# A change to a kernel

A Trainium2 kernel in raw Bass. Each change is traced through the code before it is run; then its result is given, and at the end why.

## The inputs

From the reference program:

~~~python
kernel_name = 'mk_lm_tower_d1_tok_ids1024_r4_3b31d1'
~~~

The reference program's inputs, by name, type and shape:

~~~text
x: int32 [8, 512]
L0_tok_W: float32 [50257, 256]
L0_attn_WQ_w: float32 [256, 256]
L0_attn_WQ_b: float32 [256]
L0_attn_WK_w: float32 [256, 256]
L0_attn_WK_b: float32 [256]
L0_attn_WV_w: float32 [256, 256]
L0_attn_WV_b: float32 [256]
L0_attn_Wo_w: float32 [256, 256]
L0_attn_Wo_b: float32 [256]
L0_ffn_router_w: float32 [256, 8]
L0_ffn_w1: float32 [8, 256, 256]
L0_ffn_w2: float32 [8, 256, 256]
L0_ffn_shared_gate_up: float32 [256, 512]
L0_ffn_shared_down: float32 [256, 256]
L0_ffn_shared_gate_w: float32 [256, 1]
~~~

## The kernel

This version passes the check below. Parts that the changes do not touch are left out, as marked.

~~~python
from contextlib import ExitStack
import concourse.bass as bass
from concourse import mybir
F32 = mybir.dt.float32
F32R = mybir.dt.float32r
BF16 = mybir.dt.bfloat16
I32 = mybir.dt.int32
U32 = mybir.dt.uint32
ALU = mybir.AluOpType
ACT = mybir.ActivationFunctionType
AX = mybir.AxisListType
P = 128
NB, T, D = 8, 512, 256
H, DK = 16, 16
E, F = 8, 256
TB, DC = T // P, D // P
HH = 4
HG = H // HH
CH = E + 1
STEPS = 12
LOOP_FIRST = 2
HALF = DK // 2
TERMS_Q = (0, 0, 1, 0, 2, 1)
TERMS_K = (0, 1, 0, 2, 0, 1)
NT = len(TERMS_Q)
KS = NT * DK
KM = KS + 3
LOADS = 2 * NT * 16
EPS = 1e-5
NEG = -3.0e38
SCALE = 1.0 / DK ** 0.5
MAX_FILLS = ((3,), (2,), (0, 1))
NF = HH * len(MAX_FILLS)
ROUND_KEYS = ((0,), (1,), (2, 3))
NR = len(ROUND_KEYS)
MOE_LAST = 4 * CH + 1
def max_fills(i):
    if i >= 8:
        return []
    return [3 * (i // 2) + 2] if i % 2 else [3 * (i // 2), 3 * (i // 2) + 1]
def moe_step(s, i):
    return (-2, STEPS * 3 + i - 3) if s == 0 else (-1, STEPS * (s - 1) + i - 3)
# ... lines 43 to 69 left out
class Round:
    def __init__(self, t, fixed=None):
        self.t = t
        n = t if fixed is None else fixed
        self.n = n
        self.nxt = 0 <= n + 1 < NB
        self.att = 0 <= n < NB
        self.epi = 0 <= n - 1 < NB
        self.tail = 0 <= n - 2 < NB
        self.has = {1: self.nxt, 0: self.att, -1: self.epi, -2: self.tail}
    def count(self, per, d, k):
        if isinstance(self.t, int):
            return min(max((self.t + d) * per + k, 0), NB * per)
        assert (LOOP_FIRST + d) * per + k > 0
        return self.t * per + (d * per + k)
    def held(self, eng, per, d, k):
        value = self.count(per, d, k)
        return value if isinstance(value, int) else eng.snap(eng.to_reg(value))
def lm_block_kernel(nc, x, table, pe, cos, sin2, wqkv, bqkv, wo, bo, wr, w1, w2, wgu, wdn, out, loop):
    ctx = ExitStack()
    with ctx:
        def sb(name, shape, dt=F32):
            return ctx.enter_context(nc.sbuf_tensor(name, shape, dt))
        def bank(name, n=1):
            return ctx.enter_context(nc.psum_tensor(name, [P, n, 512], F32))
        def sem(name):
            return ctx.enter_context(nc.semaphore(name))
        parts_dram = nc.dram_tensor("qk_parts", (3, 4, P, T), BF16, kind="Internal").ap()
        base_dram = nc.dram_tensor("pe_plus_bias", (T, D), F32, kind="Internal").ap()
# ... lines 99 to 115 left out
        h_in = sb("h_in", [P, TB, D])
# ... lines 117 to 124 left out
        rstd = sb("rstd", [P, TB])
        a_h, a_l = sb("a_h", [P, DC, T], F32R), sb("a_l", [P, DC, T], F32R)
        x2_h, x2_l = sb("x2_h", [P, DC, T], F32R), sb("x2_l", [P, DC, T], F32R)
        hid = sb("hid", [P, 2, T])
        cb = sb("cb", [P, 2, T])
        parts = sb("parts", [P, 3, 4, 2 * P], BF16)
        q_terms = sb("q_terms", [P, HG, HH, T], BF16)
# ... lines 132 to 160 left out
        bank_y = bank("bank_y", 2)
# ... lines 162 to 169 left out
        s_xt = sem("s_xt"); s_xh = sem("s_xh"); s_xl = sem("s_xl")
        s_qkv = sem("s_qkv"); s_qk = sem("s_qk"); s_vn = sem("s_vn"); s_v = sem("s_v")
        s_rc = sem("s_rc"); s_rs = sem("s_rs"); s_rot = sem("s_rot")
        s_qt = sem("s_qt"); s_ph = sem("s_ph"); s_pr = sem("s_pr"); s_pm = sem("s_pm"); s_pl = sem("s_pl")
        s_pw = sem("s_pw"); s_terms = [sem(f"s_terms{g}") for g in range(HG)]
        s_mf = sem("s_mf"); s_mr = sem("s_mr"); s_mc = sem("s_mc"); s_mt = sem("s_mt"); s_me = sem("s_me")
        s_mrow = [sem(f"s_mrow{g}") for g in range(HG)]
        s_sf = sem("s_sf"); s_exp = sem("s_exp"); s_mask = sem("s_mask"); s_pv = sem("s_pv")
# ... lines 178 to 185 left out
        READ = {"plain": (s_mr, HG * NF), "router": (s_lg, 3), "heads": (s_on, HG), "weights": (s_ce, 1),
                "spread": (s_cb, CH), "maxima": (s_me, HG)}
        USES = ring_uses()
        def ring_bank(use):
            return USES.index(use) % 2
# ... lines 191 to 204 left out
        def rounds(eng, body):
            for n in range(-1, LOOP_FIRST):
                body(Round(n))
            if loop:
                with eng.Fori(LOOP_FIRST, NB - 1) as t:
                    body(Round(t, fixed=3))
            else:
                for n in range(2, NB - 1):
                    body(Round(n))
            for n in (NB - 1, NB, NB + 1):
                body(Round(n))
        def seq(ap, r, d):
            if isinstance(r.t, int):
                return ap[r.t + d:r.t + d + 1]
            return ap[bass.ds(r.t + d, 1)]
        def weight_pieces():
            cut = []
            def rows(w):
                return w.rearrange("(c p) n -> p c n", p=P)
            for c in range(DC):
                cut.append((rows(wqkv)[:, c, 0:512], wqkv_h[:, c, 0:512], wqkv_l[:, c, 0:512], 512))
            cut.append((rows(wqkv)[:, :, 512:768], wqkv_h[:, :, 512:768], wqkv_l[:, :, 512:768], 512))
            cut.append((rows(wo), wo_h[:], wo_l[:], 512))
            cut.append((rows(wr), wr_h[:], wr_l[:], DC * (E + 2)))
            for c in range(DC):
                cut.append((rows(wgu)[:, c, :], wgu_h[:, c, :], wgu_l[:, c, :], 512))
            cut.append((rows(wdn), wdn_h[:], wdn_l[:], 512))
            for e in range(E):
                cut.append((rows(w1[e]), w1_h[:, :, e, :], w1_l[:, :, e, :], 512))
                cut.append((rows(w2[e]), w2_h[:, :, e, :], w2_l[:, :, e, :], 512))
            return cut
        def stage(n, width):
            flat = h1[:].rearrange("p k d -> p (k d)")[:, 512 * (n % 2):512 * (n % 2) + width]
            return flat if width == 512 and weight_shape(n) == 1 else flat.rearrange("p (c n) -> p c n", c=DC)
        def weight_shape(n):
            return 1 if len(weight_pieces()[n][1].shape) == 2 else 2
        block = ctx.enter_context(nc.Block())
        @block.sync
        def _(sp):
# ... lines 244 to 255 left out
            sp.wait_ge(s_cd, 48)
            def body(r):
                if r.nxt:
                    x_read, x2_read = r.held(sp, 1, 1, 0), r.held(sp, 1, -2, 1)
                    sp.wait_ge(s_xt, x_read)
                    sp.wait_ge(s_x2t, x2_read)
                    sp.dma_start(h_in[:], pe.rearrange("(k p) d -> p k d", p=P)).then_inc(s_tab, 16)
                    sp.wait_ge(s_gat, r.count(64, 1, 0))
                    sp.dma_start(idx[:], seq(x, r, 1).rearrange("a p k -> (a p) k")).then_inc(s_idx, 16)
                if r.att:
                    load_terms(r, 0, 3)
                if r.tail:
                    sp.wait_ge(s_fin, r.count(1, -2, 1))
                    sp.dma_start(seq(out, r, -2).rearrange("a (k p) d -> p (a k) d", p=P), o_tok[:]).then_inc(s_out, 16)
                if r.att:
                    load_maxima(r, 0, 1)
                if r.nxt:
                    for half in range(2):
                        sp.wait_ge(s_pl, r.count(TB, 1, 2 * half + 2))
                        sp.wait_ge(s_pm, r.count(TB, 1, 2 * half + 2))
                        sp.wait_ge(s_ph, r.count(TB, 1, 2 * half + 2))
                        sp.wait_ge(s_terms[3], r.count(LOADS, 0, LOADS))
                        sp.dma_start(parts_dram[:, :, :, half * 2 * P:(half + 1) * 2 * P].rearrange("a c p t -> p (a c) t"),
                                     parts[:].rearrange("p a c t -> p (a c) t")).then_inc(s_pw, 16)
                    load_terms(r, 1, 0)
                if r.att:
                    load_maxima(r, 0, 2)
                if r.nxt:
                    load_terms(r, 1, 1)
                if r.att:
                    sp.wait_ge(s_h1, r.count(1, 0, 0))
                    sp.dma_start(res[:], base_dram.rearrange("(k p) d -> p k d", p=P)).then_inc(s_tabr, 16)
                    sp.wait_ge(s_gatr, r.count(64, 0, 0))
                    sp.dma_start(idx_res[:], seq(x, r, 0).rearrange("a p k -> (a p) k")).then_inc(s_idxr, 16)
                    load_maxima(r, 0, 3)
                if r.nxt:
                    load_terms(r, 1, 2)
                    load_maxima(r, 1, 0)
            def load_maxima(r, d, g):
                turned, scored = r.held(sp, HG, d, g + 1), r.held(sp, HG * STEPS, d - 1, STEPS * (g + 1))
                sp.wait_ge(s_me, turned)
                sp.wait_ge(s_sf, scored)
                for a in range(3):
                    sp.dma_start(q_terms[KS + a:KS + a + 1, g, :, :], max_rows[HH * a:HH * (a + 1), :]).then_inc(s_mrow[g], 16)
            def load_terms(r, d, g):
                stored, scored = r.held(sp, 32, d, 32), r.held(sp, HG * STEPS, d - 1, STEPS * (g + 1))
                sp.wait_ge(s_pw, stored)
                sp.wait_ge(s_sf, scored)
                rows = slice((g % 2) * 64, (g % 2) * 64 + 64)
                for j in range(NT):
                    for c, terms, dst in ((0, TERMS_Q, q_terms), (2, TERMS_K, k_terms)):
                        sp.dma_start(dst[DK * j:DK * (j + 1), g, :, :],
                                     parts_dram[terms[j], c + g // 2, rows, :].rearrange("(h i) t -> i h t", i=DK))\
                            .then_inc(s_terms[g], 16)
            rounds(sp, body)
            sp.wait_ge(s_out, 16 * NB)
        @block.tensor
        def _(pe_eng):
            t_eng = pe_eng
            def product(dst, lh, ll, rh, rl, first, last):
                t_eng.matmul(dst, lh, rh, start=first, stop=False, skip_group_check=True)
                t_eng.matmul(dst, lh, rl, start=False, stop=False, skip_group_check=True)
                return t_eng.matmul(dst, ll, rh, start=False, stop=last, skip_group_check=True)
            def plain_scores(r, d, g, f):
                head = f // len(MAX_FILLS)
                use = ("plain", d, NF * g + f)
                t_eng.wait_ge(s_terms[g], r.count(LOADS, d, LOADS))
                t_eng.wait_ge(*ring_free(r, use))
                off = 0
                for qb in MAX_FILLS[f % len(MAX_FILLS)]:
                    last = t_eng.matmul(ring[:, ring_bank(use), off:off + (qb + 1) * P], q_terms[0:KS, g, head, qb * P:(qb + 1) * P],
                                        k_terms[0:KS, g, head, 0:(qb + 1) * P], start=True, stop=True)
                    off += (qb + 1) * P
                last.then_inc(s_mf, 1)
            def scores(r, g, i):
                t_eng.wait_ge(s_mrow[g], r.count(48, 0, 48))
                t_eng.wait_ge(s_exp, r.count(HG * STEPS, 0, STEPS * g + i))
                off = 0
                for kb in ROUND_KEYS[i // HH]:
                    n = T - kb * P
                    last = t_eng.matmul(bank_s[:, 0, off:off + n], k_terms[0:KM, g, i % HH, kb * P:(kb + 1) * P],
                                        q_terms[0:KM, g, i % HH, kb * P:T], start=True, stop=True)
                    off += n
                last.then_inc(s_sf, 1)
            def probs_v(r, d, g, rd):
                t_eng.wait_ge(s_mask, r.count(HG * STEPS, d, STEPS * g + HH * rd + HH))
                t_eng.wait_ge(s_exp, r.count(HG * STEPS, d, STEPS * g + HH * rd + HH))
                t_eng.wait_ge(s_v, r.count(1, d, 1))
                if rd == 0:
# ... lines 345 to 355 left out
            def turn(dst, src, last_sem):
                for c in range(DC):
                    for k in range(TB):
                        last = t_eng.transpose(dst[:, c, k * P:(k + 1) * P], src[:, k, c * P:(c + 1) * P], ident[:])
                last.then_inc(last_sem, 1)
            def qkv(r, k):
                n = TB
                t_eng.wait_ge(s_xh, r.count(2, 1, 2))
                t_eng.wait_ge(s_xl, r.count(2, 1, 2))
                if r.n < 0:
                    t_eng.wait_ge(s_wl, 3)
                t_eng.wait_ge(s_h1, r.count(1, -1, 1))
                t_eng.wait_ge(s_gx, r.count(2 * CH, -2, 2 * CH))
                t_eng.wait_ge(s_qk, r.count(n, 1, k))
                t_eng.wait_ge(s_vn, r.count(n, 1, k))
                for b, cols in ((0, slice(0, 512)), (1, slice(512, 768))):
                    dst = bank_fg[:, b, 0:cols.stop - cols.start]
                    for c in range(DC):
                        rows = slice(k * P, (k + 1) * P)
                        last = product(dst, a_h[:, c, rows], a_l[:, c, rows], wqkv_h[:, c, cols], wqkv_l[:, c, cols],
                                       c == 0, c == DC - 1)
                last.then_inc(s_qkv, 1)
            def turn_qk(r, k):
                if k >= 2:
                    t_eng.wait_ge(s_pr, r.count(TB, 1, k - 1))
                    t_eng.wait_ge(s_ph, r.count(TB, 1, k - 1))
                else:
                    t_eng.wait_ge(s_x2h, r.count(2, -1, 2))
                    t_eng.wait_ge(s_x2l, r.count(2, -1, 2))
                    t_eng.wait_ge(s_xh, r.count(2, 1, 2))
                    t_eng.wait_ge(s_xl, r.count(2, 1, 2))
                t_eng.wait_ge(s_rot, r.count(TB, 1, k + 1))
                for c in range(4):
                    last = t_eng.transpose(bank_y[:, k % 2, c * P:(c + 1) * P], cb[:, 0, c * P:(c + 1) * P], ident[:])
                last.then_inc(s_qt, 1)
            def experts(r, d, m, part):
                c, k = m // 4, m % 4
# ... lines 393 to 421 left out
                if k % 2 == 1:
                    cc, half = (c - 1, 1) if k == 1 else (c, 0)
                    if 0 <= cc < CH:
                        i = 2 * cc + half
                        if part == 0:
                            t_eng.wait_ge(s_gl, r.count(2 * CH, d, i + 1))
                        if part == 0 and i == 0:
                            t_eng.wait_ge(s_pr, r.count(TB, d + 2, TB))
                            t_eng.wait_ge(s_ph, r.count(TB, d + 2, TB))
                        dd = part
                        cols = slice(dd * P, dd * P + P)
# ... lines 433 to 439 left out
            def spread_weights(r, d, c):
                t_eng.wait_ge(s_ce, r.count(1, d, 1))
                t_eng.wait_ge(*ring_free(r, ("spread", d, c)))
                t_eng.matmul(ring[:, ring_bank(("spread", d, c)), :], spread[:, (c + CH - 1) % CH, :], cw_rows[:], start=True, stop=True)\
                    .then_inc(s_sp, 1)
            def body(r):
                for s in range(4):
                    for i in range(STEPS):
# ... lines 448 to 507 left out
                        if s == 0 and i == 8 and r.nxt:
                            t_eng.wait_ge(s_n1, r.count(N_OPS, 1, N_OPS))
                            t_eng.wait_ge(s_fin, r.count(1, -2, 1))
                            t_eng.wait_ge(s_pr, r.count(TB, 0, TB))
                            t_eng.wait_ge(s_ph, r.count(TB, 0, TB))
                            t_eng.wait_ge(s_x2h, r.count(2, -2, 2))
                            turn(bank_y, h_in, s_xt)
                        if s == 0 and i == 10 and r.nxt:
                            qkv(r, 0)
                        if s == 0 and i == 11 and r.epi:
                            t_eng.wait_ge(s_n2, r.count(N_OPS, -1, N_OPS))
                            t_eng.wait_ge(s_xh, r.count(2, 1, 2))
                            t_eng.wait_ge(s_xl, r.count(2, 1, 2))
                            t_eng.wait_ge(s_fin, r.count(1, -2, 1))
                            t_eng.wait_ge(s_pr, r.count(TB, 0, TB))
                            t_eng.wait_ge(s_ph, r.count(TB, 0, TB))
                            turn(bank_y, h_in, s_x2t)
                        if s == 1 and i < TB and r.nxt:
                            turn_qk(r, i)
                            if i + 1 < TB:
                                qkv(r, i + 1)
                        if s == 1 and i == 1 and r.epi:
                            t_eng.wait_ge(s_x2h, r.count(2, -1, 2))
                            t_eng.wait_ge(s_x2l, r.count(2, -1, 2))
                            if r.n <= 1:
# ... lines 533 to 550 left out
        def _(act):
            def split_weight(n):
                _, hi, _, width = weight_pieces()[n]
                if n < FIRST_PIECES:
                    act.wait_ge(s_wd[n % 2], 16 * (n // 2 + 1))
                else:
                    act.wait_ge(s_we[n % 2], 16 * ((n - FIRST_PIECES) // 2 + 1))
                nc.scalar.activation(hi, stage(n, width), ACT.Copy).then_inc(s_wh, 1)
            for n in range(FIRST_PIECES):
                split_weight(n)
# ... lines 561 to 574 left out
            def experts_high(r, d, m):
                c, k = m // 4, m % 4
                cc, half = (c, 0) if k == 2 else (c - 1, 1)
                if k % 2 == 0 and 0 <= cc < CH:
                    i = 2 * cc + half
                    act.wait_ge(s_g, r.count(2 * CH, d, i + 1))
                    act.wait_ge(s_dn, r.count(2 * CH, d, i - 1))
                    if i < 2:
                        act.wait_ge(s_qkv, r.count(TB, d + 2, TB))
                    if i < 2:
                        act.wait_ge(s_op, r.count(1, d, 1))
                    nc.scalar.activation(a_h[:, half, :], hid[:, half, :], ACT.Copy).then_inc(s_gh, 1)
            def weights_out(r, d, c):
                act.wait_ge(s_sp, r.count(CH, d, c + 1))
                if c >= 2:
                    act.wait_ge(s_g, r.count(2 * CH, d, 2 * (c - 1)))
                if c < 2:
                    act.wait_ge(s_qt, r.count(TB, d + 2, TB))
                if c < 2:
                    act.wait_ge(s_pl, r.count(TB, d + 2, TB))
                if c < 2:
                    act.wait_ge(s_g, r.count(2 * CH, d - 1, 2 * CH))
                nc.scalar.activation(cb[:, c % 2, :], ring[:, ring_bank(("spread", d, c)), :], ACT.Copy).then_inc(s_cb, 1)
            def high(src, dst, sem_out):
                for c in range(DC):
                    nc.scalar.activation(dst[:, c, :], src[:, c, :], ACT.Copy).then_inc(sem_out, 1)
            def body(r):
                for s in range(4):
                    for i in range(STEPS):
# ... lines 604 to 610 left out
                        if r.att:
                            buf, rd = (probs1 if i // HH == 1 else probs0), i // HH
                            g3 = NR * s
                            free = {0: g3, 1: g3 - 1, 2: g3 + 1}[rd]
                            act.wait_ge(s_sf, r.count(HG * STEPS, 0, STEPS * s + i + 1))
                            act.wait_ge(s_pv, r.count(HG * NR, 0, free))
                            n = T if rd == 0 else 3 * P
# ... lines 618 to 621 left out
                        if i == 0 and r.has[hd]:
                            act.wait_ge(s_pv, r.count(HG * NR, hd, NR * (hg + 1)))
                            act.wait_ge(s_ot, r.count(HG, hd, hg))
                            nc.scalar.activation(heads_t[:], bank_o[:, 0, :], ACT.Copy).then_inc(s_oe, 1)
                        pd = 1 if s == 3 else 0
                        if i == 9 and r.has[pd]:
# ... lines 628 to 630 left out
                            turned = ring[:, ring_bank(("maxima", pd, g)), :].bitcast(BF16)
                            nc.scalar.activation(max_rows[:], turned[0:3 * HH, 0:T], ACT.Copy).then_inc(s_me, 1)
                        if s == 0 and i == 5 and r.tail:
                            act.wait_ge(s_dn, r.count(2 * CH, -2, 2 * CH))
# ... lines 635 to 656 left out
                        if s == 1 and i == 4 and r.epi:
                            act.wait_ge(s_ct, r.count(1, -1, 1))
                            act.wait_ge(s_sp, r.count(CH, -2, CH))
                            turned = ring[:, ring_bank(("weights", -1, 0)), :].bitcast(BF16)
                            nc.scalar.activation(cw_rows[:], turned[:, 0:T], ACT.Copy).then_inc(s_ce, 1)
                        if s == 1 and i < TB and r.nxt:
                            k = i
                            cols = slice((k % 2) * P, (k % 2 + 1) * P)
                            act.wait_ge(s_qt, r.count(TB, 1, k + 1))
                            if k % 2 == 0:
                                act.wait_ge(s_pw, r.count(32, 1, 16 * (k // 2)))
                            nc.scalar.activation(parts[:, 0, :, cols], bank_y[:, k % 2, :].rearrange("p (c t) -> p c t", c=4),
                                                 ACT.Copy).then_inc(s_ph, 1)
                            act.wait_ge(s_pr, r.count(TB, 1, k + 1))
                            nc.scalar.activation(parts[:, 1, :, cols], cb[:, 1, :].rearrange("p (c t) -> p c t", c=4),
                                                 ACT.Copy).then_inc(s_pm, 1)
                        n = FIRST_PIECES + STEPS * (s - 1) + i
                        if r.n == 0 and FIRST_PIECES <= n + 1 < len(weight_pieces()):
                            src, _, _, width = weight_pieces()[n + 1]
# ... lines 676 to 682 left out
        def _(dve):
# ... lines 684 to 696 left out
            def low_weight(n):
                _, hi, lo, width = weight_pieces()[n]
                dve.wait_ge(s_wh, n + 1)
                v.tensor_tensor(lo, stage(n, width), hi.bitcast(F32), ALU.subtract).then_inc(s_wl, 1)
            for n in range(FIRST_PIECES):
                low_weight(n)
            def statistics(r, d, src, chain):
                for k in range(TB):
                    last = v.bn_stats(stats[:, k, :], src[:, k, :])
                last.then_inc(chain, 1)
                summed = r.held(dve, N_OPS, d, 1)
                dve.wait_ge(go, 1)
                dve.wait_ge(chain, summed)
                for k in range(TB):
                    last = v.bn_aggr(mv[:, k, :], stats[:, k, :])
                last.then_inc(chain, 1)
                dve.wait_ge(chain, r.count(N_OPS, d, 2))
                v.tensor_scalar(var_eps[:], mv[:, :, 1], EPS, None, ALU.add).then_inc(chain, 1)
            def normalise(src, chain):
                for k in range(TB):
                    last = v.tensor_scalar(h_in[:, k, :], src[:, k, :], mv[:, k, 0:1], rstd[:, k:k + 1], ALU.subtract, ALU.mult)
                last.then_inc(chain, 1)
            def low(r, d, src, hi, lo, filled, sem_out):
                for c in range(DC):
                    dve.wait_ge(filled, r.count(2, d, c + 1))
                    v.tensor_tensor(lo[:, c, :], src[:, c, :], hi[:, c, :].bitcast(F32), ALU.subtract).then_inc(sem_out, 1)
            def maxima(r, d, g, f):
                filled = r.held(dve, HG * NF, d, NF * g + f + 1)
                dve.wait_ge(go, 1)
                dve.wait_ge(s_mf, filled)
                b, off = ring_bank(("plain", d, NF * g + f)), 0
                for qb in MAX_FILLS[f % len(MAX_FILLS)]:
                    n = (qb + 1) * P
                    last = v.tensor_tensor_reduce(ring[:, b, off:off + n], ring[:, b, off:off + n], causal[:, T - n:T], 1.0, NEG,
                                                  ALU.add, ALU.max, row_max[:, qb, f // len(MAX_FILLS):f // len(MAX_FILLS) + 1])
                    off += n
                last.then_inc(s_mr, 1)
            def experts(r, d, m):
# ... lines 735 to 750 left out
                if k % 2 == 0 and 0 <= cc < CH:
                    i = 2 * cc + half
                    dve.wait_ge(s_gh, r.count(2 * CH, d, i + 1))
                    v.tensor_tensor(a_l[:, half, :], hid[:, half, :], a_h[:, half, :].bitcast(F32), ALU.subtract).then_inc(s_gl, 1)
            def weigh(r, d, i):
                dve.wait_ge(s_gx, r.count(2 * CH, d, i + 1))
                dve.wait_ge(s_cb, r.count(CH, d, i // 2 + 1))
                v.tensor_tensor(hid[:, i % 2, :], hid[:, i % 2, :], cb[:, i // 2 % 2, :], ALU.mult).then_inc(s_g, 1)
            def route(r):
                base = -1
                done = [0]
                def link(op):
                    done[0] += 1
                    op.then_inc(s_cw, 1)
                def linked():
                    dve.wait_ge(s_cw, r.count(CW_OPS, base, done[0]))
                def linked_alone():
                    so_far = r.held(dve, CW_OPS, base, done[0])
                    dve.wait_ge(go, 1)
                    dve.wait_ge(s_cw, so_far)
                lg = ring[:, ring_bank(("router", -1, 0)), 0:TB * (E + 2)].rearrange("p (k e) -> p k e", k=TB)
                dve.wait_ge(s_rt, r.count(1, -1, 1))
                v.tensor_reduce(nmax[:], lg[:, :, 0:E], AX.X, ALU.max).then_inc(s_lg, 1)
                dve.wait_ge(s_lg, r.count(3, -1, 1))
                dve.wait_ge(s_ex, r.count(1, -2, 1))
                v.tensor_tensor(logit[:, :, 0:E], lg[:, :, 0:E], nmax[:, :].unsqueeze(2).broadcast_to([P, TB, E]), ALU.subtract)\
                    .then_inc(s_lg, 1)
                v.tensor_scalar(logit[:, :, E:CH], lg[:, :, E:CH], -1.0, None, ALU.mult).then_inc(s_lg, 1)
                dve.wait_ge(s_ex, r.count(1, -1, 1))
                dve.wait_ge(s_lg, r.count(3, -1, 3))
                link(v.tensor_reduce(esum[:], ex[:, :, 0:E], AX.X, ALU.add))
                linked()
                link(v.reciprocal(erec[:], esum[:]))
                linked()
                link(v.tensor_tensor(pr[:], ex[:, :, 0:E], erec[:, :].unsqueeze(2).broadcast_to([P, TB, E]), ALU.mult))
                linked_alone()
                for k in range(TB):
                    op = v.max(top8[:, k, :], pr[:, k, :])
                link(op)
                linked_alone()
                for k in range(TB):
                    op = v.max_index(top_i[:, k, :], top8[:, k, :], pr[:, k, :])
                link(op)
                linked()
                link(v.tensor_copy(top_f[:], top_i[:, :, 0:2]))
                linked()
                for dst, j in ((pick, 0), (pick2, 1)):
                    link(v.tensor_tensor(dst[:], iota8[:, :].unsqueeze(1).broadcast_to([P, TB, E]),
                                         top_f[:, :, j:j + 1].broadcast_to([P, TB, E]), ALU.is_equal))
                linked()
                link(v.tensor_tensor(pick[:], pick[:], pick2[:], ALU.add))
                linked()
                link(v.scalar_tensor_tensor(out=cw[:, :, 0:E], in0=pick[:], scalar=0.5, in1=pr[:], op0=ALU.mult, op1=ALU.mult))
                link(v.tensor_scalar(den[:], ex[:, :, E], 1.0, None, ALU.add))
                linked()
                link(v.reciprocal(den[:], den[:]))
                linked()
                link(v.tensor_scalar(cw[:, :, E], den[:], 0.5, None, ALU.mult))
                linked()
                dve.wait_ge(s_ct, r.count(1, -2, 1))
                link(v.tensor_copy(cw_parts[:, :, 0:CH], cw[:]))
                linked()
                link(v.tensor_tensor(cw_rest[:], cw[:], cw_parts[:, :, 0:CH], ALU.subtract))
                linked()
                link(v.tensor_copy(cw_parts[:, :, CH:2 * CH], cw_rest[:]))
                linked()
                link(v.tensor_tensor(cw_parts[:, :, 2 * CH:3 * CH], cw_rest[:], cw_parts[:, :, CH:2 * CH], ALU.subtract))
                assert done[0] == CW_OPS
            def body(r):
                for s in range(4):
                    for i in range(STEPS):
# ... lines 822 to 830 left out
                        if i == 8 and r.has[pd]:
# ... lines 832 to 836 left out
                            v.scalar_tensor_tensor(out=max_rest[:], in0=row_max[:], scalar=-1.0, in1=max_parts[:, :, 0, :],
                                                   op0=ALU.mult, op1=ALU.subtract).then_inc(s_mc, 1)
                            dve.wait_ge(s_mc, r.count(n, pd, 4 * pg + 2))
                            v.tensor_copy(max_parts[:, :, 1, :], max_rest[:]).then_inc(s_mc, 1)
                            dve.wait_ge(s_mc, r.count(n, pd, 4 * pg + 3))
                            v.tensor_tensor(max_parts[:, :, 2, :], max_rest[:], max_parts[:, :, 1, :], ALU.subtract).then_inc(s_mc, 1)
                        hd, hg = (-1, 3) if s == 0 else (0, s - 1)
                        if i == 3 and r.has[hd]:
# ... lines 845 to 879 left out
                                op = v.tensor_tensor(h1[:, 2 * half:2 * half + 2, :], bank_fg[:, half, :].rearrange("p (k d) -> p k d", k=2),
                                                     res[:, 2 * half:2 * half + 2, :], ALU.add)
                            op.then_inc(s_h1, 1)
                        if s == 0 and i == 8 and r.nxt:
                            low(r, 1, bank_y, a_h, a_l, s_xh, s_xl)
                        if s == 0 and i == 8 and r.epi:
                            dve.wait_ge(s_h1, r.count(1, -1, 1))
                            statistics(r, -1, h1, s_n2)
                        if s == 0 and i == 9 and r.epi:
                            dve.wait_ge(s_n2p, r.count(1, -1, 1))
                            dve.wait_ge(s_xt, r.count(1, 1, 1))
                            normalise(h1, s_n2)
                        if s == 0 and i == 11 and r.epi:
                            low(r, -1, bank_y, x2_h, x2_l, s_x2h, s_x2l)
                        if s == 0 and i == 10 and r.nxt:
                            biased(r, 0)
                            rotated(r, 0)
                        if s == 1 and i < TB and r.nxt:
                            k = i
                            cols = slice((k % 2) * P, (k % 2 + 1) * P)
                            dve.wait_ge(s_ph, r.count(TB, 1, k + 1))
                            dve.wait_ge(s_pl, r.count(TB, 1, k))
                            v.tensor_tensor(cb[:, 1, :].rearrange("p (c t) -> p c t", c=4),
                                            bank_y[:, k % 2, :].rearrange("p (c t) -> p c t", c=4), parts[:, 0, :, cols],
                                            ALU.subtract).then_inc(s_pr, 1)
                            if k + 1 < TB:
                                biased(r, k + 1)
                            dve.wait_ge(s_pm, r.count(TB, 1, k + 1))
                            dve.wait_ge(s_pr, r.count(TB, 1, k + 1))
                            v.tensor_tensor(parts[:, 2, :, cols], cb[:, 1, :].rearrange("p (c t) -> p c t", c=4),
                                            parts[:, 1, :, cols], ALU.subtract).then_inc(s_pl, 1)
                            if k + 1 < TB:
                                rotated(r, k + 1)
                        if s == 1 and i == 1 and r.epi:
                            route(r)
                        if r.n == 0 and s >= 1:
                            n = FIRST_PIECES + STEPS * (s - 1) + i
                            if n < len(weight_pieces()):
                                low_weight(n)
            def biased(r, k):
                dve.wait_ge(s_qkv, r.count(TB, 1, k + 1))
                dve.wait_ge(s_yt, r.count(1, -2, 1))
                dve.wait_ge(s_rot, r.count(TB, 1, k))
                dve.wait_ge(s_gl, r.count(2 * CH, -2, 2 * CH))
                v.tensor_tensor(hid[:, 0, :], bank_fg[:, 0, :], bias[:, 0:2 * D], ALU.add).then_inc(s_qk, 1)
                dve.wait_ge(s_v, r.count(1, 1, 0))
                if r.n < 0:
                    dve.wait_ge(s_base, 1)
                v.tensor_tensor(v_new[:, k, :], bank_fg[:, 1, 0:D], bias[:, 2 * D:3 * D], ALU.add).then_inc(s_vn, 1)
                dve.wait_ge(s_qk, r.count(TB, 1, k + 1))
                x = hid[:, 0, :].rearrange("p (h a w) -> p h a w", a=2, w=HALF)
                y = hid[:, 1, :].rearrange("p (h a w) -> p h a w", a=2, w=HALF)
                for a in range(2):
                    sn = sin_sb[:, k:k + 1, a * HALF:(a + 1) * HALF].broadcast_to([P, 2 * H, HALF])
                    op = v.tensor_tensor(y[:, :, a, :], x[:, :, 1 - a, :], sn, ALU.mult)
                op.then_inc(s_rs, 1)
            def rotated(r, k):
                dve.wait_ge(s_rs, r.count(TB, 1, k + 1))
                dve.wait_ge(s_rc, r.count(TB, 1, k + 1))
                v.tensor_tensor(cb[:, 0, :], cb[:, 0, :], hid[:, 1, :], ALU.add).then_inc(s_rot, 1)
            rounds(dve, body)
        @block.gpsimd
        def _(pool):
            g = nc.gpsimd
            g.memset(ident[:], 0.0).then_inc(s_cq, 1)
            g.memset(spread[:], 0.0).then_inc(s_cq, 1)
            pool.wait_ge(s_cq, 2)
            g.affine_select(out=ident[:], in_=ident[:], compare_op=ALU.not_equal, fill=1.0, base=0,
                            pattern=[[-1, P]], channel_multiplier=1).then_inc(s_cp, 1)
            for a in range(3):
                g.affine_select(out=spread[:], in_=spread[:], compare_op=ALU.not_equal, fill=1.0, base=-CH * a,
                                pattern=[[-1, CH], [0, P]], channel_multiplier=1).then_inc(s_cp, 1)
                pool.wait_ge(s_cp, a + 2)
            g.iota(iota8[:], pattern=[[1, E]], base=0, channel_multiplier=0,
                   allow_small_or_imprecise_dtypes=True).then_inc(s_cp, 1)
            pool.wait_ge(s_cv, 1)
            last = causal[:, T - P:T]
            g.affine_select(out=last, in_=last, compare_op=ALU.is_ge, fill=NEG, base=0,
                            pattern=[[-1, P]], channel_multiplier=1).then_inc(s_cp, 1)
            pool.wait_ge(go, 1)
            def gather(r, d, dst, tab, ids, row_ids, done):
                here = r.held(pool, 16, d, 16)
                pool.wait_ge(go, 1)
                pool.wait_ge(tab, here)
                pool.wait_ge(ids, here)
                for k in range(TB):
                    g.indirect_dma_start(out=dst[:, k, :], out_offset=None, in_=table,
                                         in_offset=bass.IndirectOffsetOnAxis(ap=row_ids[:, k:k + 1], axis=0),
                                         compute_op=ALU.add).then_inc(done, 16)
            def power(r, d, chain, pooled):
                pool.wait_ge(chain, r.count(N_OPS, d, 3))
                g.tensor_tensor(rstd[:], var_eps[:], minus_half[:], ALU.pow).then_inc(pooled, 1)
            def body(r):
                for s in range(4):
                    for i in range(STEPS):
                        d, m = moe_step(s, i)
                        if s == 0 and i == 1 and r.att:
                            projected, used = r.held(pool, TB, 0, TB), r.held(pool, HG * NR, 0, 0)
                            pool.wait_ge(go, 1)
                            pool.wait_ge(s_vn, projected)
                            pool.wait_ge(s_pv, used)
                            g.tensor_copy(v_aug[:, :, :, 0:DK], v_new[:].rearrange("p k (h w) -> p k h w", h=H)).then_inc(s_v, 1)
                        if s == 0 and i == 2 and r.nxt:
                            gather(r, 1, h_in, s_tab, s_idx, idx, s_gat)
                        if r.att:
                            rd, head = i // HH, i % HH
                            buf = probs1 if rd == 1 else probs0
                            written = r.held(pool, HG * STEPS, 0, STEPS * s + i + 1)
                            pool.wait_ge(go, 1)
                            pool.wait_ge(s_exp, written)
                            if rd == 2:
                                blk = buf[:, head, 0:T].rearrange("p (a c) -> p a c", a=2)[:, :, 0:P]
                                pattern = [[0, 2], [1, P]]
                            else:
                                blk = buf[:, head, 0:P]
                                pattern = [[1, P]]
                            g.affine_select(out=blk, in_=blk, compare_op=ALU.is_ge, fill=0.0, base=0,
                                            pattern=pattern, channel_multiplier=-1).then_inc(s_mask, 1)
                        if s == 0 and i == 5 and r.nxt:
                            power(r, 1, s_n1, s_n1p)
                        if s == 0 and i == 9 and r.epi:
                            power(r, -1, s_n2, s_n2p)
                        k = {(0, 10): 0, (1, 0): 1, (1, 1): 2, (1, 2): 3}.get((s, i))
                        if k is not None and r.nxt:
                            pool.wait_ge(s_qk, r.count(TB, 1, k + 1))
                            pool.wait_ge(s_qt, r.count(TB, 1, k))
                            pool.wait_ge(s_g, r.count(2 * CH, -2, 2 * CH))
                            g.tensor_tensor(cb[:, 0, :].rearrange("p (h w) -> p h w", w=HALF),
                                            hid[:, 0, :].rearrange("p (h w) -> p h w", w=HALF),
                                            cos_sb[:, k:k + 1, :].broadcast_to([P, 4 * H, HALF]), ALU.mult).then_inc(s_rc, 1)
                        if s == 2 and i == 4 and r.att:
                            gather(r, 0, res, s_tabr, s_idxr, idx_res, s_gatr)
            rounds(pool, body)
N_OPS = 4
CW_OPS = 17
FIRST_PIECES = 5
def tables():
    import numpy as np
    f = np.float32
    pos = np.arange(T, dtype=f)[:, None]
    i = np.arange(D // 2, dtype=f)[None, :]
    ang = (pos / np.power(f(10000.0), f(2.0) * i / f(D))).astype(f)
    pe = np.zeros((T, D), f)
    pe[:, 0::2], pe[:, 1::2] = np.sin(ang), np.cos(ang)
    freq = f(1.0) / np.power(f(10000.0), f(2.0) * np.arange(HALF, dtype=f) / f(DK))
    rot = (pos * freq[None, :]).astype(f)
    return pe, np.cos(rot).astype(f), np.concatenate([-np.sin(rot), np.sin(rot)], 1).astype(f)
def kernel(**inputs):
# ... lines 1028 to 1046 left out
    for name, value in layout.items():
        value = np.ascontiguousarray(value)
        arrays["in_" + name] = value
        args.append(nc.dram_tensor("in_" + name, value.shape, mybir.dt.from_np(value.dtype), kind="ExternalInput").ap())
    out = nc.dram_tensor("out_0", (NB, T, D), F32, kind="ExternalOutput").ap()
# ... lines 1052 to 1054 left out
LOOP = True
~~~

## The check

Each version is built for the chip and then run in the instruction-level simulator with its race detector on. The run must end, and the outputs must be finite and agree with the reference within bounds. A version can fail by a data race, a semaphore race, a deadlock, NaN or inf, wrong values, a read of memory that it has not written, or a refusal by the build. The simulator fills memory that was never written with NaN and refuses most reads of bytes that still belong to an earlier tile. The race detector takes semaphore waits and drains, with what follows from them, as order. Queue order serves between TensorE's matmuls and transposes, except in the row-tile case below; on another engine it does not order a compute instruction's write after an earlier compute instruction's read, whatever the distance. It also counts as data races, when nothing orders them, two engines on one PSUM bank and 32-partition quadrant, reads included; two matmuls from different row tiles of one tiling mode into one bank and quadrant; and two Pool instructions in which different Q7 cores both read or both write the same 16 partitions, the cores being counted from each operand's start partition. A wait on an engine's compute instruction covers its earlier compute instructions. Most reads of SBUF or PSUM bytes last written under another tensor's name are refused, padding included.

## Change 1, to the kernel above

~~~diff
--- before.py
+++ after.py
@@ -25,6 +25,7 @@
 NT = len(TERMS_Q)
 KS = NT * DK
 KM = KS + 3
+STORES = 16 * TB
 LOADS = 2 * NT * 16
 EPS = 1e-5
 NEG = -3.0e38
@@ -125,6 +126,7 @@
         rstd = sb("rstd", [P, TB])
         a_h, a_l = sb("a_h", [P, DC, T], F32R), sb("a_l", [P, DC, T], F32R)
         x2_h, x2_l = sb("x2_h", [P, DC, T], F32R), sb("x2_l", [P, DC, T], F32R)
+        split = h_in[:].rearrange("p (b k) d -> p b (k d)", b=2)
         hid = sb("hid", [P, 2, T])
         cb = sb("cb", [P, 2, T])
         parts = sb("parts", [P, 3, 4, 2 * P], BF16)
@@ -170,7 +172,7 @@
         s_xt = sem("s_xt"); s_xh = sem("s_xh"); s_xl = sem("s_xl")
         s_qkv = sem("s_qkv"); s_qk = sem("s_qk"); s_vn = sem("s_vn"); s_v = sem("s_v")
         s_rc = sem("s_rc"); s_rs = sem("s_rs"); s_rot = sem("s_rot")
-        s_qt = sem("s_qt"); s_ph = sem("s_ph"); s_pr = sem("s_pr"); s_pm = sem("s_pm"); s_pl = sem("s_pl")
+        s_qt = sem("s_qt"); s_ph = sem("s_ph"); s_pc = sem("s_pc"); s_pr = sem("s_pr"); s_pm = sem("s_pm"); s_pl = sem("s_pl")
         s_pw = sem("s_pw"); s_terms = [sem(f"s_terms{g}") for g in range(HG)]
         s_mf = sem("s_mf"); s_mr = sem("s_mr"); s_mc = sem("s_mc"); s_mt = sem("s_mt"); s_me = sem("s_me")
         s_mrow = [sem(f"s_mrow{g}") for g in range(HG)]
@@ -256,9 +258,10 @@
             sp.wait_ge(s_cd, 48)
             def body(r):
                 if r.nxt:
-                    x_read, x2_read = r.held(sp, 1, 1, 0), r.held(sp, 1, -2, 1)
+                    x_read, x2_read, divided = r.held(sp, 1, 1, 0), r.held(sp, 1, -2, 1), r.held(sp, TB, 1, 0)
                     sp.wait_ge(s_xt, x_read)
                     sp.wait_ge(s_x2t, x2_read)
+                    sp.wait_ge(s_pl, divided)
                     sp.dma_start(h_in[:], pe.rearrange("(k p) d -> p k d", p=P)).then_inc(s_tab, 16)
                     sp.wait_ge(s_gat, r.count(64, 1, 0))
                     sp.dma_start(idx[:], seq(x, r, 1).rearrange("a p k -> (a p) k")).then_inc(s_idx, 16)
@@ -270,13 +273,14 @@
                 if r.att:
                     load_maxima(r, 0, 1)
                 if r.nxt:
-                    for half in range(2):
-                        sp.wait_ge(s_pl, r.count(TB, 1, 2 * half + 2))
-                        sp.wait_ge(s_pm, r.count(TB, 1, 2 * half + 2))
-                        sp.wait_ge(s_ph, r.count(TB, 1, 2 * half + 2))
+                    for k in range(TB):
+                        sp.wait_ge(s_pl, r.count(TB, 1, k + 1))
+                        sp.wait_ge(s_pm, r.count(TB, 1, k + 1))
+                        sp.wait_ge(s_ph, r.count(TB, 1, k + 1))
                         sp.wait_ge(s_terms[3], r.count(LOADS, 0, LOADS))
-                        sp.dma_start(parts_dram[:, :, :, half * 2 * P:(half + 1) * 2 * P].rearrange("a c p t -> p (a c) t"),
-                                     parts[:].rearrange("p a c t -> p (a c) t")).then_inc(s_pw, 16)
+                        cols = slice((k % 2) * P, (k % 2 + 1) * P)
+                        sp.dma_start(parts_dram[:, :, :, k * P:(k + 1) * P].rearrange("a c p t -> p (a c) t"),
+                                     parts[:, :, :, cols].rearrange("p a c t -> p (a c) t")).then_inc(s_pw, 16)
                     load_terms(r, 1, 0)
                 if r.att:
                     load_maxima(r, 0, 2)
@@ -298,7 +302,7 @@
                 for a in range(3):
                     sp.dma_start(q_terms[KS + a:KS + a + 1, g, :, :], max_rows[HH * a:HH * (a + 1), :]).then_inc(s_mrow[g], 16)
             def load_terms(r, d, g):
-                stored, scored = r.held(sp, 32, d, 32), r.held(sp, HG * STEPS, d - 1, STEPS * (g + 1))
+                stored, scored = r.held(sp, STORES, d, STORES), r.held(sp, HG * STEPS, d - 1, STEPS * (g + 1))
                 sp.wait_ge(s_pw, stored)
                 sp.wait_ge(s_sf, scored)
                 rows = slice((g % 2) * 64, (g % 2) * 64 + 64)
@@ -377,7 +381,7 @@
                 last.then_inc(s_qkv, 1)
             def turn_qk(r, k):
                 if k >= 2:
-                    t_eng.wait_ge(s_pr, r.count(TB, 1, k - 1))
+                    t_eng.wait_ge(s_pc, r.count(TB, 1, k - 1))
                     t_eng.wait_ge(s_ph, r.count(TB, 1, k - 1))
                 else:
                     t_eng.wait_ge(s_x2h, r.count(2, -1, 2))
@@ -426,7 +430,7 @@
                         if part == 0:
                             t_eng.wait_ge(s_gl, r.count(2 * CH, d, i + 1))
                         if part == 0 and i == 0:
-                            t_eng.wait_ge(s_pr, r.count(TB, d + 2, TB))
+                            t_eng.wait_ge(s_pc, r.count(TB, d + 2, TB))
                             t_eng.wait_ge(s_ph, r.count(TB, d + 2, TB))
                         dd = part
                         cols = slice(dd * P, dd * P + P)
@@ -508,7 +512,7 @@
                         if s == 0 and i == 8 and r.nxt:
                             t_eng.wait_ge(s_n1, r.count(N_OPS, 1, N_OPS))
                             t_eng.wait_ge(s_fin, r.count(1, -2, 1))
-                            t_eng.wait_ge(s_pr, r.count(TB, 0, TB))
+                            t_eng.wait_ge(s_pc, r.count(TB, 0, TB))
                             t_eng.wait_ge(s_ph, r.count(TB, 0, TB))
                             t_eng.wait_ge(s_x2h, r.count(2, -2, 2))
                             turn(bank_y, h_in, s_xt)
@@ -519,13 +523,13 @@
                             t_eng.wait_ge(s_xh, r.count(2, 1, 2))
                             t_eng.wait_ge(s_xl, r.count(2, 1, 2))
                             t_eng.wait_ge(s_fin, r.count(1, -2, 1))
-                            t_eng.wait_ge(s_pr, r.count(TB, 0, TB))
+                            t_eng.wait_ge(s_pc, r.count(TB, 0, TB))
                             t_eng.wait_ge(s_ph, r.count(TB, 0, TB))
                             turn(bank_y, h_in, s_x2t)
                         if s == 1 and i < TB and r.nxt:
-                            turn_qk(r, i)
                             if i + 1 < TB:
                                 qkv(r, i + 1)
+                            turn_qk(r, i)
                         if s == 1 and i == 1 and r.epi:
                             t_eng.wait_ge(s_x2h, r.count(2, -1, 2))
                             t_eng.wait_ge(s_x2l, r.count(2, -1, 2))
@@ -590,8 +594,6 @@
                     act.wait_ge(s_g, r.count(2 * CH, d, 2 * (c - 1)))
                 if c < 2:
                     act.wait_ge(s_qt, r.count(TB, d + 2, TB))
-                if c < 2:
-                    act.wait_ge(s_pl, r.count(TB, d + 2, TB))
                 if c < 2:
                     act.wait_ge(s_g, r.count(2 * CH, d - 1, 2 * CH))
                 nc.scalar.activation(cb[:, c % 2, :], ring[:, ring_bank(("spread", d, c)), :], ACT.Copy).then_inc(s_cb, 1)
@@ -659,17 +661,23 @@
                             act.wait_ge(s_sp, r.count(CH, -2, CH))
                             turned = ring[:, ring_bank(("weights", -1, 0)), :].bitcast(BF16)
                             nc.scalar.activation(cw_rows[:], turned[:, 0:T], ACT.Copy).then_inc(s_ce, 1)
+                        if s == 1 and 1 <= i <= TB and r.nxt:
+                            k = i - 1
+                            cols = slice((k % 2) * P, (k % 2 + 1) * P)
+                            act.wait_ge(s_pr, r.count(TB, 1, k + 1))
+                            act.wait_ge(s_pw, r.count(STORES, 1, 16 * (k - 1)))
+                            nc.scalar.activation(parts[:, 1, :, cols], split[:, k % 2, :].rearrange("p (c t) -> p c t", c=4),
+                                                 ACT.Copy).then_inc(s_pm, 1)
                         if s == 1 and i < TB and r.nxt:
                             k = i
                             cols = slice((k % 2) * P, (k % 2 + 1) * P)
+                            turned = bank_y[:, k % 2, :]
                             act.wait_ge(s_qt, r.count(TB, 1, k + 1))
-                            if k % 2 == 0:
-                                act.wait_ge(s_pw, r.count(32, 1, 16 * (k // 2)))
-                            nc.scalar.activation(parts[:, 0, :, cols], bank_y[:, k % 2, :].rearrange("p (c t) -> p c t", c=4),
+                            act.wait_ge(s_pl, r.count(TB, 1, k - 1))
+                            nc.scalar.activation(split[:, k % 2, :], turned, ACT.Copy).then_inc(s_pc, 1)
+                            act.wait_ge(s_pw, r.count(STORES, 1, 16 * (k - 1)))
+                            nc.scalar.activation(parts[:, 0, :, cols], turned.rearrange("p (c t) -> p c t", c=4),
                                                  ACT.Copy).then_inc(s_ph, 1)
-                            act.wait_ge(s_pr, r.count(TB, 1, k + 1))
-                            nc.scalar.activation(parts[:, 1, :, cols], cb[:, 1, :].rearrange("p (c t) -> p c t", c=4),
-                                                 ACT.Copy).then_inc(s_pm, 1)
                         n = FIRST_PIECES + STEPS * (s - 1) + i
                         if r.n == 0 and FIRST_PIECES <= n + 1 < len(weight_pieces()):
                             src, _, _, width = weight_pieces()[n + 1]
@@ -880,11 +888,11 @@
                                 op = v.tensor_tensor(h1[:, 2 * half:2 * half + 2, :], bank_fg[:, half, :].rearrange("p (k d) -> p k d", k=2),
                                                      res[:, 2 * half:2 * half + 2, :], ALU.add)
                             op.then_inc(s_h1, 1)
-                        if s == 0 and i == 8 and r.nxt:
-                            low(r, 1, bank_y, a_h, a_l, s_xh, s_xl)
                         if s == 0 and i == 8 and r.epi:
                             dve.wait_ge(s_h1, r.count(1, -1, 1))
                             statistics(r, -1, h1, s_n2)
+                        if s == 0 and i == 8 and r.nxt:
+                            low(r, 1, bank_y, a_h, a_l, s_xh, s_xl)
                         if s == 0 and i == 9 and r.epi:
                             dve.wait_ge(s_n2p, r.count(1, -1, 1))
                             dve.wait_ge(s_xt, r.count(1, 1, 1))
@@ -893,23 +901,10 @@
                             low(r, -1, bank_y, x2_h, x2_l, s_x2h, s_x2l)
                         if s == 0 and i == 10 and r.nxt:
                             biased(r, 0)
-                            rotated(r, 0)
                         if s == 1 and i < TB and r.nxt:
-                            k = i
-                            cols = slice((k % 2) * P, (k % 2 + 1) * P)
-                            dve.wait_ge(s_ph, r.count(TB, 1, k + 1))
-                            dve.wait_ge(s_pl, r.count(TB, 1, k))
-                            v.tensor_tensor(cb[:, 1, :].rearrange("p (c t) -> p c t", c=4),
-                                            bank_y[:, k % 2, :].rearrange("p (c t) -> p c t", c=4), parts[:, 0, :, cols],
-                                            ALU.subtract).then_inc(s_pr, 1)
-                            if k + 1 < TB:
-                                biased(r, k + 1)
-                            dve.wait_ge(s_pm, r.count(TB, 1, k + 1))
-                            dve.wait_ge(s_pr, r.count(TB, 1, k + 1))
-                            v.tensor_tensor(parts[:, 2, :, cols], cb[:, 1, :].rearrange("p (c t) -> p c t", c=4),
-                                            parts[:, 1, :, cols], ALU.subtract).then_inc(s_pl, 1)
-                            if k + 1 < TB:
-                                rotated(r, k + 1)
+                            rotated(r, i)
+                            if i + 1 < TB:
+                                biased(r, i + 1)
                         if s == 1 and i == 1 and r.epi:
                             route(r)
                         if r.n == 0 and s >= 1:
@@ -999,6 +994,19 @@
                             power(r, 1, s_n1, s_n1p)
                         if s == 0 and i == 9 and r.epi:
                             power(r, -1, s_n2, s_n2p)
+                        if s == 1 and 1 <= i <= TB and r.nxt:
+                            k = i - 1
+                            cols = slice((k % 2) * P, (k % 2 + 1) * P)
+                            pool.wait_ge(s_pm, r.count(TB, 1, k + 1))
+                            g.tensor_tensor(parts[:, 2, :, cols], split[:, k % 2, :].rearrange("p (c t) -> p c t", c=4),
+                                            parts[:, 1, :, cols], ALU.subtract).then_inc(s_pl, 1)
+                        if s == 1 and i < TB and r.nxt:
+                            k = i
+                            cols = slice((k % 2) * P, (k % 2 + 1) * P)
+                            rest = split[:, k % 2, :].rearrange("p (c t) -> p c t", c=4)
+                            pool.wait_ge(s_pc, r.count(TB, 1, k + 1))
+                            pool.wait_ge(s_ph, r.count(TB, 1, k + 1))
+                            g.tensor_tensor(rest, rest, parts[:, 0, :, cols], ALU.subtract).then_inc(s_pr, 1)
                         k = {(0, 10): 0, (1, 0): 1, (1, 1): 2, (1, 2): 3}.get((s, i))
                         if k is not None and r.nxt:
                             pool.wait_ge(s_qk, r.count(TB, 1, k + 1))
~~~

### Trace

1. Hunks in order.
 - `STORES = 16 * TB` = 64.
 - `split`: view of `h_in`, [P, 2, 512] F32. New semaphore `s_pc`.
 - SP: the `pe` load into `h_in` also waits `s_pl`. The two half stores on `s_pw` become four, one per k; `load_terms` waits on 64s.
 - PE: four `s_pr` waits become `s_pc`; `qkv(r, i + 1)` goes ahead of `turn_qk(r, i)`.
 - ACT: `weights_out` loses its `s_pl` wait. It copies `bank_y` to `split` and to `parts[:, 0]`, and one slot later `split` to `parts[:, 1]`, with new `s_pw` waits.
 - DVE: `statistics(r, -1, ...)` goes ahead of `low(r, 1, ...)`; both subtractions leave; `rotated` moves into s == 1.
 - Pool: takes both subtractions (`s_pr`, `s_pl`).

2. Shape of `split`. `h_in` is [128, 4, 256]; b=2 gives k=2 and (k d)=512 contiguous floats. Its view as `p (c t)`, c=4, is 4 × 128, matching `parts[:, a, :, cols]`. The bytes stay under the name `h_in`. Pool touches only SBUF; `bank_y` is read by ACT. GpSimd may not touch PSUM (the Trainium skill, PSUM page), and neither new Pool instruction does. All operands start at partition 0, so each Q7 core keeps its own 16 partitions.

3. Does the first `split` write overtake a read of `h_in`? The last PE read is `turn(bank_y, h_in, s_x2t)` at s=0, i=11. ACT writes after `act.wait_ge(s_qt, r.count(TB, 1, k + 1))`, and `turn_qk` is later on PE, so that wait covers the turn. In the other direction the `pe` load waits `s_pl` at `r.held(sp, TB, 1, 0)`: 0 in round -1, 4 in round 0, 4(t+1) in a middle round. Round 7 has no load, and `normalise(h1, s_n2)` writes `h_in` there. It waits `s_n2p`, from Pool's `power` in round 7, later on Pool than every round-6 subtraction. Each such subtraction had waited `s_pm` from ACT's read. That closes round 7.

4. Slots of `split`. k=0 uses slot 0, k=1 slot 1, k=2 slot 0 again. ACT at k=2 waits `s_pl` for `k - 1` = 1 of this token, so Pool's last read for k=0 is done; k=3 waits for 2. Pool's in-place subtraction waits `s_pc` and `s_ph`; ACT's second part waits `s_pr`; Pool's third part waits `s_pm`. The chain closes for each k.

5. Can the new order deadlock? PE at i=0: `qkv(r,1)` needs `s_qk`, `s_vn` at 1, from `biased(r,0)` at s=0, i=10. `turn_qk(r,0)` needs `s_rot` 1, from DVE's `rotated(r,0)`, which needs the Pool cosine product issued at (0,10). Then `s_qt` 1 lets ACT give `s_pc` and `s_ph`, Pool gives `s_pr`, then waits `s_qk` 2 for its k=1 product. DVE's `biased(r,1)` needs `s_qkv` 2, already issued before the turn. ACT at i=1 takes `s_pr` 1 before waiting for `s_qt` 2, and Pool's `s_pl` then follows. At i=4 only `s_pm` and `s_pl` for k=3 remain. No cycle in printed lines; PE's and ACT's omitted body lines are not judged.

6. `bank_y` and `cb`. `turn_qk` at k=2 waits `s_pc` and `s_ph` for 1, so both ACT reads of that bank are over. `cb[:, 1, :]` no longer holds a remainder, so the dropped `s_pl` wait in `weights_out` guarded a use that has gone. `cb[:, 0, :]` is still guarded by the `s_qt` wait.

7. `statistics` before `low`. Does it lose the order against the x normalisation reading `mv`? `bn_aggr` writes `mv` after `dve.wait_ge(chain, summed)`, met by the last `bn_stats`, which is later on DVE than that normalisation; the wait covers it. `power(r, -1, ...)` waits `s_n2` 3 before rewriting `rstd`, covered likewise.

8. The stores and `s_pw`. Per token SP issues k=0..3, each adding 16 to one semaphore. Before store k it waits `s_pl`, `s_pm`, `s_ph` at k+1 and `s_terms[3]`; nothing there waits for store k-1. Round -1, token 0, ACT's waits on `s_pw` are `r.count(STORES, 1, 16 * (k - 1))`: k=0 gives 0 (clamped), k=1 gives 0, k=2 gives 16, k=3 gives 32.

9. Can store 1 be in flight when ACT waits for 16? At i=2 ACT first writes `parts[:, 1]` for k=1, waiting only `s_pw` ≥ 0, and raises `s_pm` to 2. `s_ph` is already 2. Pool then raises `s_pl` to 2, and SP issues store 1. None of this asked for any of store 0's 16. ACT next copies `split` and stands at `s_pw` ≥ 16 before rewriting `parts[:, 0, :, 0:128]`, the bytes store 0 reads. Both stores can then be outstanding, and 16 can come from store 0, from store 1, or from eight of each. The Trainium skill's DMA page says that two DMAs in flight on one semaphore let the wait pass before the earlier has landed, and that completion is not FIFO per issuing engine. SP's queue order does not help.

10. Was that so with the old two halves? There ACT waited 16 only at k=2, and the second store needed `s_pl` 4, which lay behind that wait. Only one store could supply the 16, so it was sound. The new granularity removes this. At k=3 the wait for 32 has the same fault with stores 1 and 2: store 2 needs `s_pm` 3, whose ACT instruction at i=3 waits only 16. Middle round t adds 64(t+1) to each value with the same pattern. `load_terms` waits for the full 64 and is unaffected.

11. `parts_dram` reuse: the stores keep `s_terms[3]` but start one block earlier. Whether groups 0 to 2 are covered rests on PE lines left out; no finding.

12. Forecast. Operands, shapes, `h_in` reuse and progress close on printed lines. The fault is the partial wait on `s_pw` with two unordered stores incrementing it, first met at k=2 of round -1. It follows from the dependency graph on every schedule, since the detector asks what orders the increments. The overwrite of `parts` under store 0's read is its data-race consequence, but the ambiguous wait comes first. A semaphore race is expected.

Verdict before the run: it fails with a semaphore race (chance of passing: 6 in 100).

### Result

The version failed with a semaphore race.

~~~text
SemaphoreRace: Activation (I-4809) waits for semaphore $140 s_pw >= 16, which can be met by SP (I-78) (incremented it to 16) and also by SP (I-83) (incremented it to 32): on hardware the wait may pass after either.
~~~

## Trying a fix

Steps 9 and 10 found it: I-78 and I-83 are stores 0 and 1, and Activation's 16 belongs to k=2. From round 0, k=0 waits for 48 likewise, with store 3 in flight. One wait before each store on SP mends every value.

~~~diff
--- before.py
+++ after.py
@@ -279,4 +279,5 @@
                         sp.wait_ge(s_ph, r.count(TB, 1, k + 1))
                         sp.wait_ge(s_terms[3], r.count(LOADS, 0, LOADS))
+                        sp.wait_ge(s_pw, r.count(STORES, 1, 16 * k))
                         cols = slice((k % 2) * P, (k % 2 + 1) * P)
                         sp.dma_start(parts_dram[:, :, :, k * P:(k + 1) * P].rearrange("a c p t -> p (a c) t"),
~~~

Store k now follows the full 16k of its token, so its increments come after those counted by Activation's waits for 16, 32 and 48. Store completion needs no engine, so no cycle arises. The four stores of a token run one at a time but keep their split. The remaining risk is the earlier overwrite of `parts_dram`: loads of group 2 are likely covered through PE lines left out. That and other left-out lines keep some doubt. Chance of passing: 77 in 100.

The patched version passed the check.

The run confirms that waiting for 16k before store k removes the race; it was not run on a chip. The fault is cured with more order than needed: stores 0 and 1 no longer overlap, which a semaphore per slot would allow. "with store 3 in flight" is false: ACT's `s_sf` waits put k=0 of round 0 behind `load_terms`, which waited for 64. The forecast's group 2 cover was a guess.

## Why change 1 failed

Among DMAs each adding 16 to one semaphore, a count decides nothing unless any increment outside it is ordered after the wait, or after the increments counted. The message names stores 0 and 1, and store 1 is ordered after neither. Before change 1 the second store lay behind ACT's wait. On a chip, the Trainium skill's DMA page allows such a wait to pass before the earlier store lands, so ACT could overwrite bytes of `parts` still being read (not run).

The trace in hindsight. Step 9 decided it, with step 10 explaining why the two half stores had been sound. One step has a false number: step 10, "adds 64(t+1) to each value". Step 8's k=0 value is 0 only through the clamp; in middle round t the wait is 64(t+1) - 16, and 48 in round 0. Step 3's "Each such subtraction had waited `s_pm`" holds only for the subtractions that raise `s_pl`; those that raise `s_pr` wait for `s_pc` and `s_ph`. Its conclusion stands, since the `s_pl` ones come later on Pool.

Step 7 leans on the x normalisation, and step 11 on PE lines, that are left out. The message settles steps 9 and 12 for the wait of 16. It does not report the wait for 32 at k=3; the patched version orders store 2 after that count too. Step 11's doubt concerns the loads of groups 0 to 2, which no wait printed beside the stores names; the stores wait only for `s_terms[3]`, as before. The patched version passed the simulator, but the lines that would show what covers those loads are left out.

To carry over. When a change splits a DMA store into smaller ones on one semaphore, check for each partial wait whether the next store can be issued before that wait is met; if it can, and nothing orders it after the earlier store's increments, the count does not say which store landed.
